# A change to a kernel

A Trainium2 kernel in Tile for eight cores. Each change is traced through the code before it is run; then its result is given, and at the end why.

## The inputs

The reference program's inputs, by name, type and shape, before any split over the cores:

~~~text
x: bfloat16 [1, 384, 384, 128]
L0_conv_norm_g: bfloat16 [128]
L0_conv_norm_b: bfloat16 [128]
L0_conv_Wl: bfloat16 [128, 128]
L0_conv_bl: bfloat16 [128]
L0_conv_Wlg: bfloat16 [128, 128]
L0_conv_blg: bfloat16 [128]
L0_conv_Wr: bfloat16 [128, 128]
L0_conv_br: bfloat16 [128]
L0_conv_Wrg: bfloat16 [128, 128]
L0_conv_brg: bfloat16 [128]
L0_conv_onorm_g: bfloat16 [128]
L0_conv_onorm_b: bfloat16 [128]
L0_conv_Wout: bfloat16 [128, 128]
L0_conv_bout: bfloat16 [128]
L0_conv_Wg: bfloat16 [128, 128]
L0_conv_bg: bfloat16 [128]
L1_conv_W_left: bfloat16 [128, 128]
L1_conv_b_left: bfloat16 [128]
L1_conv_W_right: bfloat16 [128, 128]
L1_conv_b_right: bfloat16 [128]
L1_conv_W_gate: bfloat16 [128, 128]
L1_conv_b_gate: bfloat16 [128]
L1_conv_W_eq: bfloat16 [128, 128]
L1_conv_b_eq: bfloat16 [128]
L1_conv_W_out: bfloat16 [128, 128]
L1_conv_b_out: bfloat16 [128]
L1_conv_ln_scale: bfloat16 [128]
L1_conv_ln_bias: bfloat16 [128]
~~~

## The kernel

This version passes the check below.

~~~python
import contextlib
from concourse import mybir
from concourse.kernels.custom_comms.operand import get_peer_info
from concourse.libnrt import PhysicalAddress, logical_to_physical_core_id
from concourse.masks import make_identity
BF = mybir.dt.bfloat16
F32 = mybir.dt.float32
I32 = mybir.dt.int32
ALU = mybir.AluOpType
ACT = mybir.ActivationFunctionType
GROUPS = [list(range(8))]
N = 384
C = 128
ROWS = 48
NB = 4
RB = 12
EPS = 1e-5
MAGIC = 0x5F3759DF
def input_shard_spec():
    return {"x": (None, ("core_a", "core_b", "hbm"), None, None)}
def _pa(arm, rank):
    logical = arm.logical - arm.logical % 8 + rank
    return PhysicalAddress.from_phys(logical_to_physical_core_id(logical, arm.node_id_4), node_id=arm.node_id_4)
def _moments(E, pool, st, nm, rstd, n, tag):
    def tmp(k, dt=F32):
        return pool.tile([128, n], dt, tag=tag + k, name=tag + k)
    d, m, v, i, y, t = tmp("d"), tmp("m"), tmp("v"), tmp("i", I32), tmp("y"), tmp("t")
    E.tensor_tensor(d, st[:, :, 1], st[:, :, 4], ALU.subtract)
    E.scalar_tensor_tensor(m, st[:, :, 2], EPS * C, st[:, :, 5], ALU.add, ALU.add)
    E.scalar_tensor_tensor(d, d, 0.25, d, ALU.mult, ALU.mult)
    E.scalar_tensor_tensor(v, m, 1.0 / C, d, ALU.mult, ALU.add)
    E.tensor_scalar(i, v.bitcast(I32), 1, None, ALU.logical_shift_right)
    E.tensor_scalar(y.bitcast(I32), i, -1, MAGIC, ALU.mult, ALU.add)
    if nm is not None:
        E.tensor_tensor(nm, st[:, :, 1], st[:, :, 4], ALU.add)
        E.tensor_scalar(nm, nm, -0.5, None, ALU.mult)
    for k in range(2):
        E.tensor_tensor(t, y, y, ALU.mult)
        E.scalar_tensor_tensor(t, t, -0.5, v, ALU.mult, ALU.mult)
        E.scalar_tensor_tensor(rstd if k else y, t, 1.5, y, ALU.add, ALU.mult)
def kernel(tc, ins, outs):
    nc = tc.nc
    x, out = ins["x"], outs[0]
    V, S, G, T = nc.vector, nc.scalar, nc.gpsimd, nc.tensor
    with contextlib.ExitStack() as es, contextlib.ExitStack() as es_p1:
        const = es.enter_context(tc.sbuf_pool(name="const", bufs=1))
        big = es.enter_context(tc.sbuf_pool(name="big", bufs=1))
        lrp = es.enter_context(tc.sbuf_pool(name="lrp", bufs=1))
        LB = 8 * 48 * RB * 2
        L = [lrp.tile([128, 8, 3, 16, RB], BF, name=f"L{b}", offset=b * LB) for b in range(NB)]
        Rr = big.tile([128, 48, 3, 8, NB, 4], BF, name="Rr")
        sx = const.tile([128, ROWS], F32, name="sx")
        p1 = es_p1.enter_context(tc.sbuf_pool(name="p1", bufs=2, reuse_waits="tile"))
        X = [p1.tile([128, 4, 3, 128], BF, name=f"X{k}", bufs=1) for k in range(ROWS // 4)]
        def xrow(r):
            return X[r // 4][:, r % 4]
        def load_x(k):
            nc.sync.dma_start(out=X[k].rearrange("p r s c -> p r (s c)"),
                              in_=x[0, 4 * k:4 * k + 4].rearrange("r (p s) c -> p r (s c)", s=3))
        load_x(0)
        ident = const.tile([128, 128], BF, name="ident")
        make_identity(nc, ident)
        ones = const.tile([128, 1], BF, name="ones")
        V.memset(ones, 1.0)
        Wcat = const.tile([128, 512], BF, name="Wcat")
        Wout = const.tile([128, 128], BF, name="Wout")
        Wg = const.tile([128, 128], BF, name="Wg")
        Wle = const.tile([128, 128], BF, name="Wle")
        Wgate = const.tile([128, 128], BF, name="Wgate")
        WrF = const.tile([128, 128], F32, name="WrF")
        WoC = const.tile([128, 128], BF, name="WoC")
        CC = const.tile([128, 128], BF, name="CC")
        lnsb = const.tile([128, 2, 128], BF, name="lnsb")
        vec = const.tile([128, 16], F32, name="vec")
        bo, bgx, ble, bgt, b384, bout1 = (vec[:, k:k + 1] for k in range(6))
        warm = const.tile([128, 1], BF, name="warm")
        S.activation(warm, ones, ACT.Sigmoid)
        groups = [(0, 2), (2, 6), (6, 12), (12, 24), (24, 36), (36, 48)]
        gst = {}
        def stats_rows(g, rows):
            r0, r1 = groups[g]
            if g not in gst:
                gst[g] = (p1.tile([128, 36, 6], F32, name="st"), p1.tile([128, 36], F32, name="nm"),
                          p1.tile([128, 36], F32, name="rstd"))
            for r in rows:
                for s in range(3):
                    V.bn_stats(gst[g][0][:, (r - r0) * 3 + s], xrow(r)[:, s])
            if r1 - 1 in rows:
                nt = 3 * (r1 - r0)
                st, nm, rstd = gst[g]
                _moments(V, p1, st[:, 0:nt], nm[:, 0:nt], rstd[:, 0:nt], nt, f"a{nt}_")
        stats_rows(0, range(0, 2))
        with tc.sbuf_pool(name="prep", bufs=1) as pp, tc.psum_pool(name="prepp", bufs=1) as pps:
            vrow = pp.tile([2, 128], BF, name="vrow")
            raw = pp.tile([128, 4, 128], BF, name="raw")
            brow = pp.tile([1, 4, 128], BF, name="brow")
            for k, nme in enumerate(("norm_g", "norm_b")):
                nc.scalar.dma_start(out=vrow[k:k + 1, :], in_=ins["L0_conv_" + nme][None, :])
            for k, nme in enumerate(("Wl", "Wr", "Wlg", "Wrg")):
                (nc.sync if k % 2 else nc.scalar).dma_start(out=raw[:, k], in_=ins["L0_conv_" + nme][:, :])
            for k, nme in enumerate(("bl", "br", "blg", "brg")):
                (nc.sync if k % 2 else nc.scalar).dma_start(out=brow[:, k], in_=ins["L0_conv_" + nme][None, :])
            vps = pps.tile([128, 2], BF, name="vps")
            T.transpose(vps, vrow, ident[0:2, 0:2])
            vc = pp.tile([128, 2], F32, name="vc")
            V.tensor_copy(vc, vps)
            A0 = pp.tile([128, 128], BF, name="A0")
            G.affine_select(out=A0, in_=ident, pattern=[[0, 128]], compare_op=ALU.is_gt,
                            fill=-1.0, base=127, channel_multiplier=-1)
            M = pp.tile([128, 128], BF, name="M")
            V.tensor_scalar(M, A0, vc[:, 0:1], None, ALU.mult)
            V.tensor_copy(M[:, 127:128], vc[:, 1:2])
            e127 = pp.tile([1, 128], BF, name="e127")
            V.memset(e127, 0.0)
            V.memset(e127[:, 127:128], 1.0)
            wps = pps.tile([128, 512], F32, name="wps")
            T.matmul(wps, M, raw.rearrange("c g h -> c (g h)"), start=True, stop=False)
            T.matmul(wps, e127, brow.rearrange("c g h -> c (g h)"), start=False, stop=True)
            V.tensor_copy(Wcat, wps)
        for k in range(1, ROWS // 4):
            load_x(k)
        with tc.psum_pool(name="ps1", bufs=2, reuse_waits="tile") as ps1:
            zbuf = [p1.tile([128, 6, 128], BF, name=f"z{k}", bufs=1) for k in range(4)]
            for zb in zbuf:
                G.memset(zb, 1.0)
            last = {}
            def normalise(t):
                r = 2 * t
                g = next(k for k, (a, e) in enumerate(groups) if a <= r < e)
                st, nm, rstd = gst[g]
                z = zbuf[t % 4]
                for k in range(6):
                    rr = r + k // 3
                    i = (rr - groups[g][0]) * 3 + k % 3
                    eng = V if t == 0 and k % 2 else G
                    inst = eng.tensor_scalar(z[:, k, 0:127], xrow(rr)[:, k % 3, 0:127],
                                             nm[:, i:i + 1], rstd[:, i:i + 1], ALU.add, ALU.mult)
                last[G] = inst
                if g + 1 < len(groups):
                    a, e = groups[g + 1]
                    n = (groups[g][1] - groups[g][0]) // 2
                    i = (r - groups[g][0]) // 2
                    per = -(-(e - a) // max(1, n - 1 if n > 3 else n))
                    rows = range(min(e, a + i * per), min(e, a + i * per + per))
                    if len(rows):
                        return lambda: stats_rows(g + 1, rows)
                return lambda: None
            def project(t, LRs):
                r = 2 * t
                z = zbuf[t % 4]
                zfull = ps1.tile([128, 8, 128], BF, name="zps")
                zps = zfull[:, 0:6]
                sxp = zfull[:, 6:8].rearrange("p a b -> p (a b)").bitcast(F32)
                for k in range(6):
                    T.transpose(zps[:, k], z[:, k], ident)
                for k in range(6):
                    T.matmul(sxp[:, k // 3:k // 3 + 1], xrow(r + k // 3)[:, k % 3], ones,
                             start=(k % 3 == 0), stop=(k % 3 == 2))
                zT = p1.tile([128, 6, 128], BF, name="zT")
                S.copy(zT, zps)
                V.tensor_copy(sx[:, r:r + 2], sxp[:, 0:2])
                for q in range(2):
                    rr = r + q
                    pos = (rr % RB % 3) * 4 + rr % RB // 3
                    pr = ps1.tile([128, 3, 512], F32, name="pr")
                    for k in range(3):
                        T.matmul(pr[:, k], zT[:, 3 * q + k], Wcat, start=True, stop=True)
                    sg = p1.tile([128, 3, 256], BF, name="sg")
                    last[S] = S.activation(sg, pr[:, :, 256:512], ACT.Sigmoid)
                    last[V] = V.tensor_tensor(
                        LRs[:, :, :, :, :, pos].rearrange("p l d s h -> p s (l d) h"),
                        pr[:, :, 0:256].rearrange("p s (m h) -> p s m h", h=16),
                        sg.rearrange("p s (m h) -> p s m h", h=16), ALU.mult)
            def exchange(b, LRs):
                Rt = p1.tile([128, 8, 3, 16, RB], BF, name="Rt")
                with tc.collective(replica_groups=GROUPS, shared_outs=[Rt, L[b]], sems=2) as cc:
                    inc = [cc.remote_dma_broadcast_einops(
                        dst.rearrange("p e s h r -> p e (s h r)"),
                        LRs[:, k].rearrange("p e s h r -> p e (s h r)"),
                        remote_sem=cc.sems[k], rearrange="R p S f -> S p R f")
                        for k, dst in ((1, Rt), (0, L[b]))]
                    cc.wait_inc(cc.sems[1], inc[0], acquire=[Rt])
                    cc.wait_inc(cc.sems[0], inc[1], acquire=[L[b]])
                return Rt
            def reorder(b, Rt, late):
                for sp, E in enumerate((G, V, S)):
                    with tc.issue_after(last[E].ins) if late else contextlib.nullcontext():
                        (E.copy if E is S else E.tensor_copy)(
                            Rr[:, :, sp, :, b, :],
                            Rt[:, :, :, :, sp * 4:sp * 4 + 4].rearrange("p e s h u -> p (s h) e u"))
            normalise(0)()
            Rts = {}
            for t in range(ROWS // 2):
                b = t // 6
                if t % 6 == 0:
                    LRs = p1.tile([128, 2, 8, 3, 16, RB], BF, name="LRs")
                more = normalise(t + 1) if t + 1 < ROWS // 2 else None
                project(t, LRs)
                if more:
                    more()
                if t % 6 == 5:
                    Rts[b] = exchange(b, LRs)
                if t % 6 == 4 and b:
                    reorder(b - 1, Rts[b - 1], True)
                if t == 7:
                    _late_weights(tc, nc, ps1, ins, ident, Wout, Wg, Wle, Wgate, WrF, WoC, CC, lnsb,
                                  bo, bgx, ble, bgt, b384, bout1)
            reorder(NB - 1, Rts[NB - 1], False)
        es_p1.close()
        with tc.sbuf_pool(name="p2", bufs=2, reuse_waits="tile") as p2, \
                tc.psum_pool(name="ps2", bufs=1, reuse_waits="tile") as ps2:
            crs, css, stats, xrs, subs = {}, {}, {}, {}, {}
            P = [{} for _ in range(ROWS // 2)]
            def bank2():
                return ps2.tile([128, 2, 512], F32, name="mm", bufs=3)
            def einsum_group(b, i):
                if i == 0:
                    css[b] = p2.tile([128, 8, RB, 3, 16], BF, name="cs", bufs=1)
                sp, half = i // 2, i % 2
                ep = bank2()
                for hl in range(8):
                    h = half * 8 + hl
                    for s in range(3):
                        T.matmul(ep[:, hl // 4, hl % 4 * 96:hl % 4 * 96 + 96],
                                 Rr[:, s * 16 + h, sp].rearrange("p e b u -> p (e b u)"),
                                 L[b][:, :, s, h, :], start=(s == 0), stop=(s == 2))
                for c in range(2):
                    dst = css[b][:, :, :, sp, half * 8 + c * 4:half * 8 + c * 4 + 4].rearrange("p d r l -> p (d r) l")
                    src = ep[:, c, 0:384].rearrange("p (l f) -> p f l", l=4)
                    (V.tensor_copy if (b == 0 and c) else S.copy)(dst, src)
            def core_exchange(b):
                cs = css[b]
                cr = p2.tile([128, 8, RB, 3, 16], BF, name="cr", bufs=3)
                with tc.collective(replica_groups=GROUPS, shared_outs=[cr], sems=1) as cc:
                    inc = cc.remote_dma_broadcast_einops(
                        cr.rearrange("p d r s h -> p d (r s h)"),
                        cs.rearrange("p d r s h -> p d (r s h)"),
                        remote_sem=cc.sems[0], rearrange="R p S f -> S p R f")
                    cc.wait_inc(cc.sems[0], inc, acquire=[cr])
                crs[b] = cr
                stats[b] = (p2.tile([128, RB * 3, 6], F32, name="st2"),
                            p2.tile([128, RB * 3], F32, name="nm2"),
                            p2.tile([128, RB * 3], F32, name="rstd2"))
            def core_stats(b, sub):
                st, nm, rstd = stats[b]
                for t in range(sub * 12, sub * 12 + 12):
                    V.bn_stats(st[:, t], crs[b][:, :, t // 3, t % 3, :])
                w = slice(sub * 12, sub * 12 + 12)
                _moments(V, p2, st[:, w], nm[:, w], rstd[:, w], 12, "b")
            def where(t):
                k = t // 2
                return k // 3, k % 3, t % 2
            def load(k):
                b, sub = k // 3, k % 3
                xrs[k] = p2.tile([128, 4, 3, 128], BF, name="xr", bufs=3)
                i0 = RB * b + sub
                nc.sync.dma_start(out=xrs[k].rearrange("p r s c -> p r (s c)"),
                                  in_=x[0, i0:i0 + 10:3].rearrange("r (p s) c -> p r (s c)", s=3))
            def mm(W, rhs):
                ps = bank2()
                for q in range(2):
                    T.matmul(ps[:, q, 0:N], W, rhs[:, q], start=True, stop=True)
                return ps
            def stage_a(t):
                b, sub, rp = where(t)
                d = P[t]
                xps = ps2.tile([128, 2, 3, 128], BF, name="tp", bufs=2)
                for q in range(2):
                    for s in range(3):
                        T.transpose(xps[:, q, s], xrs[t // 2][:, rp * 2 + q, s], ident)
                d["xT"] = xT = p2.tile([128, 2, N], BF, name="xT", bufs=6)
                S.activation(xT, xps.rearrange("h q s p -> h q (s p)"), ACT.Identity, bias=bout1)
                gp = mm(Wg, xT)
                d["g"] = p2.tile([128, 2, N], BF, name="g_", bufs=6)
                S.activation(d["g"], gp[:, :, 0:N], ACT.Sigmoid, bias=bgx)
            def stage_n(t):
                b, sub, rp = where(t)
                st, nm, rstd = stats[b]
                P[t]["n"] = n_ = p2.tile([128, 2, 3, 128], BF, name="n_", bufs=3)
                for q in range(2):
                    pos = sub * 4 + rp * 2 + q
                    for s in range(3):
                        i = pos * 3 + s
                        G.tensor_scalar(n_[:, q, s].rearrange("p (e h) -> p e h", e=8), crs[b][:, :, pos, s, :],
                                        nm[:, i:i + 1], rstd[:, i:i + 1], ALU.add, ALU.mult)
            def stage_b(t):
                n_ = P[t]["n"]
                nps = ps2.tile([128, 2, 3, 128], BF, name="tp", bufs=2)
                for q in range(2):
                    for s in range(3):
                        T.transpose(nps[:, q, s], n_[:, q, s], ident)
                P[t]["nT"] = p2.tile([128, 2, N], BF, name="nT")
                S.copy(P[t]["nT"], nps.rearrange("h q s p -> h q (s p)"))
            def stage_c(t):
                d = P[t]
                zo = mm(Wout, d["nT"])
                d["sz"] = p2.tile([128, 2], F32, name="sz", bufs=3)
                d["zg"] = p2.tile([128, 2, N], BF, name="zg", bufs=3)
                for q in range(2):
                    V.scalar_tensor_tensor(d["zg"][:, q], zo[:, q, 0:N], bo, d["g"][:, q], ALU.add, ALU.mult,
                                           accum_out=d["sz"][:, q:q + 1])
                d["x1"] = p2.tile([128, 2, N], BF, name="x1", bufs=3)
                V.tensor_tensor(d["x1"], d["zg"], d["xT"], ALU.add)
                b, sub, rp = where(t)
                i0 = b * RB + sub + rp * 6
                V.tensor_tensor(d["sz"], d["sz"], sx[:, i0:i0 + 4:3], ALU.add)
            def stage_d(t):
                d = P[t]
                gt = mm(Wgate, d["x1"])
                gs = p2.tile([128, 2, N], BF, name="gs")
                S.activation(gs, gt[:, :, 0:N], ACT.Sigmoid, bias=bgt)
                le = mm(Wle, d["x1"])
                rsp = le[:, 1, N:N + 2]
                T.matmul(rsp, WrF, d["sz"], start=True, stop=True)
                d["y"] = y = d["zg"]
                V.scalar_tensor_tensor(y, le[:, :, 0:N], ble, gs, ALU.add, ALU.mult)
                rs = p2.tile([128, 2], F32, name="rs")
                V.tensor_scalar(rs, rsp, b384, None, ALU.add)
                d["Wi"] = p2.tile([128, 2, 128], BF, name="Wi")
                for q in range(2):
                    V.tensor_scalar(d["Wi"][:, q], WoC, rs[:, q:q + 1], None, ALU.mult)
            def stage_e(t):
                d = P[t]
                k, rp = t // 2, t % 2
                if rp == 0:
                    subs[k] = (p2.tile([128, 2, 6, 128], BF, name="u"), p2.tile([128, 12, 6], F32, name="st3"))
                u, st = subs[k]
                fin = bank2()
                for q in range(2):
                    for s in range(3):
                        f = fin[:, q, s * 128:s * 128 + 128]
                        T.matmul(f, d["y"][:, q, s * 128:s * 128 + 128], d["Wi"][:, q], start=True, stop=False)
                        T.matmul(f, d["x1"][:, q, s * 128:s * 128 + 128], CC, start=False, stop=True)
                S.copy(u[:, rp].rearrange("p (q s) c -> p q (s c)", q=2), fin[:, :, 0:N])
                for i in range(6):
                    V.bn_stats(st[:, rp * 6 + i], u[:, rp, i])
            def stage_f(k):
                u, st = subs[k]
                rs3 = p2.tile([128, 12], F32, name="rs3")
                _moments(V, p2, st, None, rs3, 12, "f")
                subs[k] = (u, rs3, p2.tile([128, 12, 128], BF, name="o", bufs=3))
            def stage_g(k, rp):
                u, rs3, o = subs[k]
                u, rs3, o = u[:, rp], rs3[:, rp * 6:rp * 6 + 6], o[:, rp * 6:rp * 6 + 6]
                for t in range(6):
                    S.activation(u[:, t], u[:, t], ACT.Copy, scale=rs3[:, t:t + 1])
                V.tensor_tensor(u, u, lnsb[:, 0:1].to_broadcast([128, 6, 128]), ALU.mult)
                G.tensor_tensor(o, u, lnsb[:, 1:2].to_broadcast([128, 6, 128]), ALU.add)
            def send(k):
                o = subs[k][2].rearrange("p (r s) c -> p r (s c)", s=3)
                b, sub = k // 3, k % 3
                if k % 2:
                    land = lrp.tile([128, 7, 4, N], BF, name=f"land{k}", offset=0)
                else:
                    land = p2.tile([128, 7, 4, N], BF, name="land", bufs=1)
                def rows(r):
                    i0 = ROWS * r + RB * b + sub
                    return out[0, i0:i0 + 10:3].rearrange("u (p s) c -> p u (s c)", s=3)
                with tc.collective(replica_groups=GROUPS, shared_outs=[land], sems=1, stream="land",
                                   alternate_barrier_sems=True) as cc:
                    for arm in tc.SwitchCoreId([mybir.EngineType.Pool, mybir.EngineType.SP], n=128):
                        me = arm.logical % 8
                        if me == 0:
                            cc.wait_entry_barrier(synchronizes=[land])
                            total = sum(bin(get_peer_info(_pa(arm, r), arm.pa).peer_dma_mask).count("1")
                                        for r in range(1, 8))
                            cc.wait_inc(cc.sems[0], total, acquire=[land])
                            nc.sync.dma_start(out=rows(0), in_=o)
                            for r in range(1, 8):
                                nc.sync.dma_start(out=rows(r), in_=land[:, r - 1])
                        else:
                            peer = get_peer_info(arm.pa, _pa(arm, 0))
                            cc.remote_dma(land[:, me - 1], o, remote_sem=cc.sems[0],
                                          pid=peer.peer_pid, routing_id=peer.peer_routing_id,
                                          dma_engine_mask=peer.peer_dma_mask)
            LEAD = 3
            NP = ROWS // 2
            load(0)
            load(1)
            load(2)
            for i in range(6):
                einsum_group(0, i)
            core_exchange(0)
            for t in range(LEAD + 1):
                stage_a(t)
            for i in range(6):
                einsum_group(1, i)
            core_exchange(1)
            core_stats(0, 0)
            core_stats(0, 1)
            stage_n(0)
            for t in range(NP + 5):
                if 3 <= t < NP + 3:
                    stage_e(t - 3)
                if 2 <= t < NP + 2:
                    stage_d(t - 2)
                if 1 <= t < NP + 1:
                    stage_c(t - 1)
                if t < NP:
                    stage_b(t)
                if t + 1 < NP:
                    stage_n(t + 1)
                if t + LEAD + 1 < NP:
                    if t % 2 == 0 and (t + LEAD + 1) // 2 + 1 < 12 and (t + LEAD + 1) // 2 + 1 not in xrs:
                        load((t + LEAD + 1) // 2 + 1)
                    stage_a(t + LEAD + 1)
                if t < 6:
                    einsum_group(2 + t // 3, t % 3 * 2)
                    einsum_group(2 + t // 3, t % 3 * 2 + 1)
                    if t == 2:
                        core_exchange(2)
                if t == 6:
                    core_exchange(3)
                if t % 2 == 0 and t // 2 + 2 < 12:
                    core_stats((t // 2 + 2) // 3, (t // 2 + 2) % 3)
                if t >= 5 and t % 2 == 1:
                    stage_f((t - 5) // 2)
                    stage_g((t - 5) // 2, 0)
                if t >= 6 and t % 2 == 0:
                    stage_g((t - 6) // 2, 1)
                if t >= 8 and t % 2 == 0:
                    send((t - 8) // 2)
            send(11)
def _late_weights(tc, nc, pps, ins, ident, Wout, Wg, Wle, Wgate, WrF, WoC, CC, lnsb,
                  bo, bgx, ble, bgt, b384, bout1):
    V, T = nc.vector, nc.tensor
    with tc.sbuf_pool(name="prep2", bufs=1) as pp:
        cols = ("L0_conv_onorm_g", "L0_conv_onorm_b", "L0_conv_bout", "L0_conv_bg", "L1_conv_b_left",
                "L1_conv_b_right", "L1_conv_b_gate", "L1_conv_b_eq", "L1_conv_b_out")
        vrow = pp.tile([9, 128], BF, name="vrow2")
        for k, nme in enumerate(cols):
            nc.sync.dma_start(out=vrow[k:k + 1, :], in_=ins[nme][None, :])
        w5 = pp.tile([128, 7, 128], BF, name="w5")
        for k, nme in enumerate(("L0_conv_Wout", "L0_conv_Wg", "L1_conv_W_left", "L1_conv_W_eq",
                                 "L1_conv_W_gate", "L1_conv_W_out", "L1_conv_W_right")):
            nc.sync.dma_start(out=w5[:, k], in_=ins[nme][:, :])
        lnrow = pp.tile([1, 2, 128], BF, name="lnrow")
        nc.sync.dma_start(out=lnrow[:, 0], in_=ins["L1_conv_ln_scale"][None, :])
        nc.sync.dma_start(out=lnrow[:, 1], in_=ins["L1_conv_ln_bias"][None, :])
        psb = pps.tile([128, 8, 128], BF, name="zps").rearrange("p a b -> p (a b)")
        ps = psb.bitcast(F32)
        T.transpose(psb[:, 0:9], vrow, ident[0:9, 0:9])
        vb = pp.tile([128, 9], BF, name="vb")
        V.tensor_copy(vb, psb[:, 0:9])
        vc = pp.tile([128, 9], F32, name="vc2")
        V.tensor_copy(vc, vb)
        og, ob, bout0, bg0, bl1, br1, bgate1, beq1, bo1 = (vc[:, k:k + 1] for k in range(9))
        onesr = pp.tile([1, 128], BF, name="onesr")
        V.memset(onesr, 1.0)
        T.matmul(ps[:, 256:512], onesr, lnrow.rearrange("a b c -> a (b c)"), start=True, stop=True)
        V.tensor_copy(lnsb, ps[:, 256:512].rearrange("p (b c) -> p b c", b=2))
        V.tensor_scalar(Wout, w5[:, 0], og, None, ALU.mult)
        V.tensor_copy(Wg, w5[:, 1])
        V.tensor_tensor(Wle, w5[:, 2], w5[:, 3], ALU.add)
        V.tensor_copy(Wgate, w5[:, 4])
        V.tensor_copy(WrF, w5[:, 6])
        for k, (W, j) in enumerate(((w5[:, 0], 1), (Wg, 8), (Wle, 8), (Wgate, 8))):
            T.matmul(ps[:, 64 + k:65 + k], W, vb[:, j:j + 1], start=True, stop=True)
        V.tensor_tensor(bo, ps[:, 64:65], bout0, ALU.add)
        V.tensor_tensor(bgx, bg0, ps[:, 65:66], ALU.subtract)
        V.tensor_tensor(ble, bl1, beq1, ALU.add)
        V.tensor_tensor(ble, ble, ps[:, 66:67], ALU.subtract)
        V.tensor_tensor(bgt, bgate1, ps[:, 67:68], ALU.subtract)
        V.tensor_scalar(b384, br1, float(N), None, ALU.mult)
        V.tensor_copy(bout1, bo1)
        V.tensor_scalar(CC, ident, -1.0 / C, None, ALU.add)
        woT = pp.tile([128, 128], BF, name="woT")
        T.transpose(psb[:, 0:128], w5[:, 5], ident)
        V.tensor_copy(woT, psb[:, 0:128])
        T.matmul(ps[:, 128:256], woT, CC, start=True, stop=True)
        V.tensor_copy(WoC, ps[:, 128:256])
~~~

## The check

Each version is built for the chip and then run in the instruction-level simulator with its race detector on. The run must end, and the outputs must be finite and agree with the reference within bounds. A version can fail by a data race, a semaphore race, a deadlock, NaN or inf, wrong values, a read of memory that it has not written, or a refusal by the build. The simulator fills memory that was never written with NaN and refuses most reads of bytes that still belong to an earlier tile. Tile gives a tile its slot at its first write; tiles of one tag take their slots in the order in which the code first writes them, while other ready work may be reordered; a deadlock over slots is found when the kernel is built.

## Change 1, to the kernel above

~~~diff
--- before.py
+++ after.py
@@ -16,28 +16,35 @@
 RB = 12
 EPS = 1e-5
 MAGIC = 0x5F3759DF
+NZ = 6
 def input_shard_spec():
     return {"x": (None, ("core_a", "core_b", "hbm"), None, None)}
 def _pa(arm, rank):
     logical = arm.logical - arm.logical % 8 + rank
     return PhysicalAddress.from_phys(logical_to_physical_core_id(logical, arm.node_id_4), node_id=arm.node_id_4)
-def _moments(E, pool, st, nm, rstd, n, tag):
-    def tmp(k, dt=F32):
-        return pool.tile([128, n], dt, tag=tag + k, name=tag + k)
-    d, m, v, i, y, t = tmp("d"), tmp("m"), tmp("v"), tmp("i", I32), tmp("y"), tmp("t")
+def _variance(E, pool, st, v, n, tag):
+    d = pool.tile([128, n], F32, tag=tag + "d", name=tag + "d")
+    m = pool.tile([128, n], F32, tag=tag + "m", name=tag + "m")
     E.tensor_tensor(d, st[:, :, 1], st[:, :, 4], ALU.subtract)
     E.scalar_tensor_tensor(m, st[:, :, 2], EPS * C, st[:, :, 5], ALU.add, ALU.add)
     E.scalar_tensor_tensor(d, d, 0.25, d, ALU.mult, ALU.mult)
     E.scalar_tensor_tensor(v, m, 1.0 / C, d, ALU.mult, ALU.add)
+def _rsqrt(E, pool, v, rstd, n, tag):
+    i = pool.tile([128, n], I32, tag=tag + "i", name=tag + "i")
+    y = pool.tile([128, n], F32, tag=tag + "y", name=tag + "y")
+    t = pool.tile([128, n], F32, tag=tag + "t", name=tag + "t")
     E.tensor_scalar(i, v.bitcast(I32), 1, None, ALU.logical_shift_right)
     E.tensor_scalar(y.bitcast(I32), i, -1, MAGIC, ALU.mult, ALU.add)
-    if nm is not None:
-        E.tensor_tensor(nm, st[:, :, 1], st[:, :, 4], ALU.add)
-        E.tensor_scalar(nm, nm, -0.5, None, ALU.mult)
     for k in range(2):
         E.tensor_tensor(t, y, y, ALU.mult)
         E.scalar_tensor_tensor(t, t, -0.5, v, ALU.mult, ALU.mult)
         E.scalar_tensor_tensor(rstd if k else y, t, 1.5, y, ALU.add, ALU.mult)
+def _moments(E, pool, st, nm, rstd, n, tag):
+    v = pool.tile([128, n], F32, tag=tag + "v", name=tag + "v")
+    E.tensor_tensor(nm, st[:, :, 1], st[:, :, 4], ALU.add)
+    E.tensor_scalar(nm, nm, -0.5, None, ALU.mult)
+    _variance(E, pool, st, v, n, tag)
+    _rsqrt(E, pool, v, rstd, n, tag)
 def kernel(tc, ins, outs):
     nc = tc.nc
     x, out = ins["x"], outs[0]
@@ -75,21 +82,24 @@
         bo, bgx, ble, bgt, b384, bout1 = (vec[:, k:k + 1] for k in range(6))
         warm = const.tile([128, 1], BF, name="warm")
         S.activation(warm, ones, ACT.Sigmoid)
-        groups = [(0, 2), (2, 6), (6, 12), (12, 24), (24, 36), (36, 48)]
+        groups = [(0, 2), (2, 4), (4, 8), (8, 12), (12, 18), (18, 24), (24, 36), (36, 48)]
         gst = {}
-        def stats_rows(g, rows):
-            r0, r1 = groups[g]
-            if g not in gst:
-                gst[g] = (p1.tile([128, 36, 6], F32, name="st"), p1.tile([128, 36], F32, name="nm"),
-                          p1.tile([128, 36], F32, name="rstd"))
+        def group_of(r):
+            return next(k for k, (a, e) in enumerate(groups) if a <= r < e)
+        def stats_rows(rows):
             for r in rows:
+                g = group_of(r)
+                r0, r1 = groups[g]
+                if g not in gst:
+                    gst[g] = [p1.tile([128, 36] + k, F32, name=nme, bufs=3)
+                              for nme, k in (("st", [6]), ("nm", []), ("rstd", []))]
+                st, nm, rstd = gst[g]
                 for s in range(3):
-                    V.bn_stats(gst[g][0][:, (r - r0) * 3 + s], xrow(r)[:, s])
-            if r1 - 1 in rows:
-                nt = 3 * (r1 - r0)
-                st, nm, rstd = gst[g]
-                _moments(V, p1, st[:, 0:nt], nm[:, 0:nt], rstd[:, 0:nt], nt, f"a{nt}_")
-        stats_rows(0, range(0, 2))
+                    V.bn_stats(st[:, (r - r0) * 3 + s], xrow(r)[:, s])
+                if r == r1 - 1:
+                    nt = 3 * (r1 - r0)
+                    _moments(V, p1, st[:, 0:nt], nm[:, 0:nt], rstd[:, 0:nt], nt, f"a{nt}_")
+        stats_rows(range(0, 4))
         with tc.sbuf_pool(name="prep", bufs=1) as pp, tc.psum_pool(name="prepp", bufs=1) as pps:
             vrow = pp.tile([2, 128], BF, name="vrow")
             raw = pp.tile([128, 4, 128], BF, name="raw")
@@ -120,15 +130,15 @@
         for k in range(1, ROWS // 4):
             load_x(k)
         with tc.psum_pool(name="ps1", bufs=2, reuse_waits="tile") as ps1:
-            zbuf = [p1.tile([128, 6, 128], BF, name=f"z{k}", bufs=1) for k in range(4)]
+            zbuf = [p1.tile([128, 6, 128], BF, name=f"z{k}", bufs=1) for k in range(NZ)]
             for zb in zbuf:
-                G.memset(zb, 1.0)
+                G.memset(zb[:, :, 127:128], 1.0)
             last = {}
             def normalise(t):
                 r = 2 * t
-                g = next(k for k, (a, e) in enumerate(groups) if a <= r < e)
+                g = group_of(r)
                 st, nm, rstd = gst[g]
-                z = zbuf[t % 4]
+                z = zbuf[t % NZ]
                 for k in range(6):
                     rr = r + k // 3
                     i = (rr - groups[g][0]) * 3 + k % 3
@@ -136,18 +146,9 @@
                     inst = eng.tensor_scalar(z[:, k, 0:127], xrow(rr)[:, k % 3, 0:127],
                                              nm[:, i:i + 1], rstd[:, i:i + 1], ALU.add, ALU.mult)
                 last[G] = inst
-                if g + 1 < len(groups):
-                    a, e = groups[g + 1]
-                    n = (groups[g][1] - groups[g][0]) // 2
-                    i = (r - groups[g][0]) // 2
-                    per = -(-(e - a) // max(1, n - 1 if n > 3 else n))
-                    rows = range(min(e, a + i * per), min(e, a + i * per + per))
-                    if len(rows):
-                        return lambda: stats_rows(g + 1, rows)
-                return lambda: None
             def project(t, LRs):
                 r = 2 * t
-                z = zbuf[t % 4]
+                z = zbuf[t % NZ]
                 zfull = ps1.tile([128, 8, 128], BF, name="zps")
                 zps = zfull[:, 0:6]
                 sxp = zfull[:, 6:8].rearrange("p a b -> p (a b)").bitcast(F32)
@@ -188,23 +189,27 @@
                         (E.copy if E is S else E.tensor_copy)(
                             Rr[:, :, sp, :, b, :],
                             Rt[:, :, :, :, sp * 4:sp * 4 + 4].rearrange("p e s h u -> p (s h) e u"))
-            normalise(0)()
-            Rts = {}
+            normalise(0)
+            LRs, Rts = {}, {}
+            ahead = 4
             for t in range(ROWS // 2):
                 b = t // 6
                 if t % 6 == 0:
-                    LRs = p1.tile([128, 2, 8, 3, 16, RB], BF, name="LRs")
-                more = normalise(t + 1) if t + 1 < ROWS // 2 else None
-                project(t, LRs)
-                if more:
-                    more()
-                if t % 6 == 5:
-                    Rts[b] = exchange(b, LRs)
-                if t % 6 == 4 and b:
+                    LRs[b] = p1.tile([128, 2, 8, 3, 16, RB], BF, name="LRs")
+                if t + 1 < ROWS // 2:
+                    normalise(t + 1)
+                project(t, LRs[b])
+                upto = min(ROWS, ahead + (4 if t < 2 else 3))
+                stats_rows(range(ahead, upto))
+                ahead = upto
+                if t % 6 == 1 and b:
+                    Rts[b - 1] = exchange(b - 1, LRs[b - 1])
+                if t % 6 == 5 and b:
                     reorder(b - 1, Rts[b - 1], True)
-                if t == 7:
+                if t == 9:
                     _late_weights(tc, nc, ps1, ins, ident, Wout, Wg, Wle, Wgate, WrF, WoC, CC, lnsb,
                                   bo, bgx, ble, bgt, b384, bout1)
+            Rts[NB - 1] = exchange(NB - 1, LRs[NB - 1])
             reorder(NB - 1, Rts[NB - 1], False)
         es_p1.close()
         with tc.sbuf_pool(name="p2", bufs=2, reuse_waits="tile") as p2, \
@@ -295,15 +300,12 @@
                 d = P[t]
                 zo = mm(Wout, d["nT"])
                 d["sz"] = p2.tile([128, 2], F32, name="sz", bufs=3)
-                d["zg"] = p2.tile([128, 2, N], BF, name="zg", bufs=3)
+                d["zg"] = p2.tile([128, 2, N], BF, name="zg", bufs=6)
                 for q in range(2):
                     V.scalar_tensor_tensor(d["zg"][:, q], zo[:, q, 0:N], bo, d["g"][:, q], ALU.add, ALU.mult,
                                            accum_out=d["sz"][:, q:q + 1])
-                d["x1"] = p2.tile([128, 2, N], BF, name="x1", bufs=3)
+                d["x1"] = p2.tile([128, 2, N], BF, name="x1", bufs=6)
                 V.tensor_tensor(d["x1"], d["zg"], d["xT"], ALU.add)
-                b, sub, rp = where(t)
-                i0 = b * RB + sub + rp * 6
-                V.tensor_tensor(d["sz"], d["sz"], sx[:, i0:i0 + 4:3], ALU.add)
             def stage_d(t):
                 d = P[t]
                 gt = mm(Wgate, d["x1"])
@@ -311,43 +313,58 @@
                 S.activation(gs, gt[:, :, 0:N], ACT.Sigmoid, bias=bgt)
                 le = mm(Wle, d["x1"])
                 rsp = le[:, 1, N:N + 2]
-                T.matmul(rsp, WrF, d["sz"], start=True, stop=True)
+                b, sub, rp = where(t)
+                i0 = b * RB + sub + rp * 6
+                T.matmul(rsp, WrF, sx[:, i0:i0 + 4:3], start=True, stop=False)
+                T.matmul(rsp, WrF, d["sz"], start=False, stop=True)
                 d["y"] = y = d["zg"]
                 V.scalar_tensor_tensor(y, le[:, :, 0:N], ble, gs, ALU.add, ALU.mult)
                 rs = p2.tile([128, 2], F32, name="rs")
                 V.tensor_scalar(rs, rsp, b384, None, ALU.add)
-                d["Wi"] = p2.tile([128, 2, 128], BF, name="Wi")
+                d["Wi"] = p2.tile([128, 2, 128], BF, name="Wi", bufs=6)
                 for q in range(2):
                     V.tensor_scalar(d["Wi"][:, q], WoC, rs[:, q:q + 1], None, ALU.mult)
-            def stage_e(t):
+            def finals(t):
                 d = P[t]
-                k, rp = t // 2, t % 2
-                if rp == 0:
-                    subs[k] = (p2.tile([128, 2, 6, 128], BF, name="u"), p2.tile([128, 12, 6], F32, name="st3"))
-                u, st = subs[k]
                 fin = bank2()
                 for q in range(2):
                     for s in range(3):
                         f = fin[:, q, s * 128:s * 128 + 128]
                         T.matmul(f, d["y"][:, q, s * 128:s * 128 + 128], d["Wi"][:, q], start=True, stop=False)
                         T.matmul(f, d["x1"][:, q, s * 128:s * 128 + 128], CC, start=False, stop=True)
-                S.copy(u[:, rp].rearrange("p (q s) c -> p q (s c)", q=2), fin[:, :, 0:N])
-                for i in range(6):
-                    V.bn_stats(st[:, rp * 6 + i], u[:, rp, i])
+                return fin
+            def stage_e(t):
+                k, rp = t // 2, t % 2
+                if rp == 0:
+                    subs[k] = (p2.tile([128, 6, 6], F32, name="st3"), p2.tile([128, 6], F32, name="sq"))
+                st, sq = subs[k]
+                fin = finals(t)
+                for s in range(3):
+                    V.bn_stats(st[:, rp * 3 + s], fin[:, 0, s * 128:s * 128 + 128])
+                    junk = p2.tile([128, 128], BF, name="junk")
+                    S.activation(junk, fin[:, 1, s * 128:s * 128 + 128], ACT.Square,
+                                 accum_out=sq[:, rp * 3 + s:rp * 3 + s + 1])
             def stage_f(k):
-                u, st = subs[k]
-                rs3 = p2.tile([128, 12], F32, name="rs3")
-                _moments(V, p2, st, None, rs3, 12, "f")
-                subs[k] = (u, rs3, p2.tile([128, 12, 128], BF, name="o", bufs=3))
-            def stage_g(k, rp):
-                u, rs3, o = subs[k]
-                u, rs3, o = u[:, rp], rs3[:, rp * 6:rp * 6 + 6], o[:, rp * 6:rp * 6 + 6]
-                for t in range(6):
-                    S.activation(u[:, t], u[:, t], ACT.Copy, scale=rs3[:, t:t + 1])
-                V.tensor_tensor(u, u, lnsb[:, 0:1].to_broadcast([128, 6, 128]), ALU.mult)
-                G.tensor_tensor(o, u, lnsb[:, 1:2].to_broadcast([128, 6, 128]), ALU.add)
+                st, sq = subs[k]
+                v = p2.tile([128, 2, 6], F32, name="v3")
+                rs3 = p2.tile([128, 2, 6], F32, name="rs3")
+                _variance(V, p2, st, v[:, 0], 6, "f")
+                V.tensor_scalar(v[:, 1], sq, 1.0 / C, EPS, ALU.mult, ALU.add)
+                _rsqrt(V, p2, v.rearrange("p a b -> p (a b)"), rs3.rearrange("p a b -> p (a b)"), 12, "f")
+                subs[k] = (rs3, p2.tile([128, 12, 128], BF, name="o", bufs=3))
+            def stage_g(t):
+                rs3, o = subs[t // 2]
+                rp = t % 2
+                fin = finals(t)
+                o = o[:, rp * 6:rp * 6 + 6]
+                for q in range(2):
+                    for s in range(3):
+                        S.activation(o[:, q * 3 + s], fin[:, q, s * 128:s * 128 + 128], ACT.Copy,
+                                     scale=rs3[:, q, rp * 3 + s:rp * 3 + s + 1])
+                G.tensor_tensor(o, o, lnsb[:, 0:1].to_broadcast([128, 6, 128]), ALU.mult)
+                G.tensor_tensor(o, o, lnsb[:, 1:2].to_broadcast([128, 6, 128]), ALU.add)
             def send(k):
-                o = subs[k][2].rearrange("p (r s) c -> p r (s c)", s=3)
+                o = subs[k][1].rearrange("p (r s) c -> p r (s c)", s=3)
                 b, sub = k // 3, k % 3
                 if k % 2:
                     land = lrp.tile([128, 7, 4, N], BF, name=f"land{k}", offset=0)
@@ -415,9 +432,9 @@
                     core_stats((t // 2 + 2) // 3, (t // 2 + 2) % 3)
                 if t >= 5 and t % 2 == 1:
                     stage_f((t - 5) // 2)
-                    stage_g((t - 5) // 2, 0)
+                    stage_g(t - 5)
                 if t >= 6 and t % 2 == 0:
-                    stage_g((t - 6) // 2, 1)
+                    stage_g(t - 5)
                 if t >= 8 and t % 2 == 0:
                     send((t - 8) // 2)
             send(11)
~~~

### Trace

1. Hunks in order.
- `_moments` splits into `_variance` (tags d, m) and `_rsqrt` (i, y, t), with v still allocated in `_moments`.
- `groups` goes from 6 to 8 entries. Tags st, nm, rstd go to bufs=3, and `stats_rows` walks rows freely.
- zbuf goes from 4 to 6 tiles, and the memset covers column 127 only.
- The main loop changes the stats pace (`ahead`) and moves exchange to t%6==1, reorder to t%6==5 and `_late_weights` to t==9.
- `stage_c`/`stage_d`: the sx sum moves from VectorE into a second accumulating matmul. zg, x1 and Wi get bufs=6.
- `stage_e`/`f`/`g`: u is gone. The final matmuls are computed twice through `finals`. Statistics come from PSUM: bn_stats for q=0, Square with `accum_out` into sq for q=1. The new tags are sq, junk and v3.
- `send` takes `subs[k][1]`, and the `stage_g` call indices change.

2. Are statistics complete before `normalise` reads them? `ahead` starts at 4 and rises to 8 (t=0), 12 (t=1), 15, 18 (t=3), 21, 24 (t=5), 27, 30, 33, 36 (t=9), 39, 42, 45, 48 (t=13).
- Trip t calls `normalise(t+1)`, rows 2t+2 and 2t+3. t=0 needs rows 2,3 of group 1, done by `stats_rows(range(0, 4))`.
- t=1 needs rows 4,5 of group 2 (4..8), closed at the end of t=0. t=3 needs group 3, closed at t=1. t=5 needs group 4, closed at t=3. t=8 needs group 5, closed at t=5.
- t=11 needs row 24, group 6, closed at t=9. t=17 needs row 36, group 7, closed at t=13.
- Past 48 the range is empty. `if r == r1 - 1` meets every group end, because rows are consecutive. Every rstd is written before its reader.

3. Do three st slots suffice? Group 3 takes group 0's slot at t=1, after `normalise(0)`. Group 4 takes group 1's at t=2, after rows 2,3 were normalised at t=0. Group 5 takes group 2's at t=4, whose last use was at t=2. Group 6 takes group 3's at t=6, last use t=4. Group 7 takes group 4's at t=10, last use t=7. Each release lies earlier in the code, so no slot cycle forms.

4. z: the memset now writes only `zb[:, :, 127:128]`. Does a transpose read unwritten columns? `normalise` writes 0:127 for all six k, and column 127 is never overwritten. `T.transpose(zps[:, k], z[:, k], ident)` sees 128 written columns. Writer and reader both use `t % NZ`. Closed.

5. Moments arithmetic. `_variance` gives (st2+st5+EPS·C)/C + d²/4 as before, and nm depends only on st. The tag sizes stay at nt = 6, 12, 18, 36. `_rsqrt` receives a rearranged v in `stage_f` and calls `.bitcast(I32)`; the rearranged `sxp` already takes a bitcast, so that access form exists.

6. Exchange. LRs has two slots.
- LRs[2] is first written at t=12, and LRs[0] is sent at t=7. LRs[3] is written at t=18, and LRs[1] is sent at t=13. LRs[2] goes at t=19 and LRs[3] after the loop.
- Rt: Rt[0] arrives at t=7 and is read at t=11. Rt[1]: 13, 17. Rt[2]: 19, 23, in the slot of Rt[0]. Rt[3] follows the loop in the slot of Rt[1], already read at t=17.
- Could a peer write Rt while it is still read locally? Rt is named in `shared_outs`, as before, and the reuse distance is no shorter than one full block. The collective order is still exchange 0..3, then the core exchanges, so `cc.sems` and the `wait_inc` amounts keep their pairing.
- `reorder` under `issue_after(last[E].ins)` refers to instructions of trips already coded, so the edge points backwards.

7. `_late_weights` at t=9: outside the helper its constants are first read in the second phase. Its zps tile takes the tag's next slot after `project(9)`. The a36_ moments come from `stats_rows` in the same trip, ahead of the call. Nothing is needed earlier.

8. rsp. `T.matmul(rsp, WrF, sx[:, i0:i0 + 4:3], start=True, stop=False)`, then sz with start=False.
- rsp is columns 384..385 of bank 1 of `le`. The le matmul for q=1 finished its own group first. The Trainium skill's PSUM page says `first_mm` clears bits of the whole bank, not data, so le's 384 columns keep their values.
- No other matmul falls into that bank before the second one, which finds the bits set and adds.
- sx is F32, written in phase 1 by `V.tensor_copy(sx[:, r:r + 2], sxp[:, 0:2])`. Slice i0:i0+4:3 has 2 elements, matching rsp. The sum is linear, so the value is unchanged.

9. Lifetimes of zg, x1, Wi. Pair p writes zg and x1 at trip p+1, y in place of zg and Wi at p+2. `stage_e` reads at p+3 and `stage_g` at p+5 (t=5→0, 6→1, 27→22, 28→23). Pair p+6 writes zg at p+7 and Wi at p+8. Six slots hold, and `stage_g` reads y, x1 and Wi intact.

10. finals, PSUM. mm has 3 slots of two banks (6) and tp has 2, so 8 in all. Each f opens and closes its group before the next opens, so cleared bits harm nobody. In `stage_e` VectorE reads fin[:, 0] and ScalarE reads fin[:, 1]. Is that a collision? They are different banks, each of 512 fp32. `stage_g`'s fin is read by activations that wait on rs3, which needs only `stage_f`, coded before it, so no slot cycle forms.

11. Values. Is raw sum-of-squares a variance? CC is I − 1/C, and WoC passes through CC, so fin has near-zero row mean; the earlier code also subtracted no mean. v[:,1] = sq/C + EPS agrees with `_variance`. Indices: st and sq use rp*3+s, rs3 is [q][rp*3+s], read as `rs3[:, q, rp * 3 + s...]`. The o position rp*6+q*3+s is what `send` expects as (r s). sq columns are all written by both rp before `stage_f`. Whether `accum_out` on an activation starts from zero is the builder's matter; the Trainium skill says it adds results along the free dimension and does not describe the start.

12. Operands. bn_stats reads PSUM F32 on VectorE, and ScalarE reads PSUM with an SBUF scale; the PSUM page allows both reads. In `stage_g` GpSimd touches only o and lnsb in SBUF. junk is written and never read; its slots need only writer order.

13. Sub slots. st3[k] is read at t=5+2k; the slot returns at `stage_e` of pair 2k+4, t=2k+7. rs3[k] is last read at 2k+6, and k+2 is written at 2k+9. o[k] is sent at 2k+8, and k+3 starts at 2k+11. Closed.

14. Space, second phase, bytes per partition.
- const 4160, Rr 36864, lrp 36864: 77888.
- p2: cs 9216, cr 27648, st2/nm2/rstd2 2368, xr 9216, xT 9216, g_ 9216, n_ 4608, nT 3072, sz 96, zg 9216, x1 9216, gs 3072, rs 64, Wi 3072, st3 320, sq 64, junk 512, v3 128, rs3 128, o 9216, land 21504, moments b 768, f 512: 132448.
- Total 210336, against about 208 KiB = 212992. It fits by about 2,500 bytes. The first phase sums to about 196 KB with prep2 and fits easily.

15. No fault was found. The riskiest new access is the second read of y, x1 and Wi at trip p+5, closed by bufs=6 with the next write at p+7. The narrow SBUF margin and the start value of `accum_out` remain the residual doubts. The forecast is a pass.

Verdict before the run: it passes the check (chance of passing: 79 in 100).

### Result

The version passed the check.

## Why change 1 passed

A near version read memory that it had not written, or went out of bounds:

~~~text
concourse.bass_interp.WorkerFailure: Worker process crashed during simulation: 1 (exit code 1), 2 (exit code 1), 3 (exit code 1), 4 (exit code 1), 5 (exit code 1), 6 (exit code 1), 7 (exit code 1), 8 (exit code 1)
Worker 1 raised RuntimeError: Attempt to read data for sbuf tensor nm_311 (id: 73) accessed memory that's uninitialized
(The other workers' errors are in this exception's `raised`, and on stderr.)
~~~

From that version to this one:

~~~diff
--- before.py
+++ after.py
@@ -200,6 +200,7 @@
                     normalise(t + 1)
                 project(t, LRs[b])
-                stats_rows(range(ahead, min(ROWS, ahead + 3)))
-                ahead = min(ROWS, ahead + 3)
+                upto = min(ROWS, ahead + (4 if t < 2 else 3))
+                stats_rows(range(ahead, upto))
+                ahead = upto
                 if t % 6 == 1 and b:
                     Rts[b - 1] = exchange(b - 1, LRs[b - 1])
~~~

The easiest break was the statistics running late. `nm` and `rstd` of a group are written only when `r == r1 - 1`, that is at the group's last row, while `normalise(t + 1)` reads them before `stats_rows` runs in the same trip.

Trip 1 normalises rows 4 and 5, in the group `(4, 8)`. That group must therefore close in trip 0. With `upto = min(ROWS, ahead + (4 if t < 2 else 3))`, `ahead` goes from 4 to 8 in trip 0, so row 7 is included and `_moments` writes `nm` in time.

The near version adds 3: trip 0 covers rows 4, 5 and 6, and row 7 comes in trip 1 after its reader. Its message names an uninitialized sbuf tensor `nm_311`; the recount leaves only the `nm` of this group, which nothing had yet written. Recounted at pace 3, the later groups close in time: row 11 in trip 2 for trip 3, row 17 in trip 4 for trip 5, row 23 in trip 6 for trip 8, row 35 in trip 10 for trip 11, row 47 in trip 14 for trip 17. Only the group `(4, 8)`, read in trip 1, was short.

The rule comes from the code's order and from the message: Tile orders a read after the writes that precede it in the code, and a read coded before its tile's first write sees unwritten memory or bytes that still belong to an earlier tile.

The trace in hindsight. The forecast was right. Step 2 decided it: it runs `ahead` to 8 in trip 0 and finds group 2 "closed at the end of t=0", exactly the margin that the near version lacks. Recounted without change were the slot reuse of step 3, the exchange trips of step 6, the six-slot lifetimes of step 9 and the 210336 bytes of step 14.

Step 15 ranks the second read of `y`, `x1` and `Wi` as the riskiest; the near run shows that the pace of step 2 was tighter, with no row to spare in trip 0. Step 11 left the starting value of `accum_out` open as the builder's matter; the result settles it in the simulator, and the build settles that the tiles fit, though it does not print the margin. Neither was run on a chip.

To carry over. When statistics are produced in groups at a fixed pace and the group's result is written only at its last row, list for each trip the row that closes the group its reader needs, with the reader placed before the producer in the trip, and check the first trips separately.
